# A change to a kernel

A Trainium2 kernel in Tile. Each change is traced through the code before it is run; then its result is given, and at the end why.

## The inputs

The reference program's inputs, by name, type and shape:

~~~text
x: float32 [1, 4096, 512]
ctx_1024: float32 [1, 3202, 512]
itok_BxS2_4_31999: int32 [1, 3202]
ctxb_2048x64: float32 [1, 3202, 64]
L0_xattn_A: float32 [64, 64]
L0_xattn_Bmat: float32 [512, 64]
L0_xattn_Cmat: float32 [64, 512]
L0_xattn_W_in: float32 [512, 512]
L0_xattn_b_in: float32 [512]
L0_xattn_W_qkv: float32 [1536, 512]
L0_xattn_b_qkv: float32 [1536]
L0_xattn_W_o: float32 [512, 512]
L0_xattn_b_o: float32 [512]
L0_xattn_W_prog: float32 [512, 64]
L0_xattn_b_prog: float32 [512]
L0_xattn_g1: float32 [512]
L0_xattn_beta1: float32 [512]
L0_xattn_g2: float32 [512]
L0_xattn_beta2: float32 [512]
~~~

## The kernel

This version passes the check below. Parts that the changes do not touch are left out, as marked.

~~~python
from contextlib import ExitStack
import concourse.bass as bass
import concourse.tile as tile
from concourse import mybir
from concourse.masks import make_identity
from concourse._compat import with_exitstack
F32 = mybir.dt.float32
BF16 = mybir.dt.bfloat16
I32 = mybir.dt.int32
AF = mybir.ActivationFunctionType
ALU = mybir.AluOpType
AX = mybir.AxisListType
PSUM = bass.MemoryType.PSUM
DRAM = bass.MemoryType.DRAM
T, S2, H, NH, HD, NS = 4096, 3202, 512, 8, 64, 64
P = 128
NC = H // P
NCH = 26
CK = 124
NDC = NCH // 2
GC = 4
QB = 512
# ... lines 23 to 29 stand in the diff
NCK = T // L // 2
TOL = 2.0**-21
def keys(c):
    return CK if c < GC else CK - 1
def key0(c):
    return c * (CK - 1) + min(c, GC)
@with_exitstack
def xattn_ssm_kernel(
    ctx: ExitStack,
    tc: tile.TileContext,
    x: bass.AP,
    ctx_in: bass.AP,
    ctxb: bass.AP,
    at: bass.AP,
    bmat: bass.AP,
    cmat: bass.AP,
    w_in: bass.AP,
    b_in: bass.AP,
    wqkv_t: bass.AP,
    b_qkv: bass.AP,
    wo_t: bass.AP,
    b_o: bass.AP,
    wprog_t: bass.AP,
    b_prog: bass.AP,
    g1: bass.AP,
    beta1: bass.AP,
    g2: bass.AP,
    beta2: bass.AP,
    out: bass.AP,
):
# ... lines 60 to 67 stand in the diff
    make_identity(nc, ident)
    ones = const.tile([P, HD], F32, name="ones")
    nc.vector.memset(ones, 1.0)
    neg_half = const.tile([P, 1], F32, name="neg_half")
    nc.gpsimd.memset(neg_half, -0.5)
    g1s = const.tile([P, NC], F32, name="g1s")
    be1s = const.tile([P, NC], F32, name="be1s")
    g2s = const.tile([P, NC], F32, name="g2s")
    be2s = const.tile([P, NC], F32, name="be2s")
    bqkv = const.tile([P, 3 * NC], F32, name="bqkv")
    for t, src in ((g1s, g1), (be1s, beta1), (g2s, g2), (be2s, beta2), (bqkv, b_qkv)):
        nc.sync.dma_start(t, src)
    wc = const.tile([P, NC, NS], F32, name="wc")
    bu = const.tile([P, 1], F32, name="bu")
    rowb = const.tile([P, H], F32, name="rowb")
    modb = const.tile([P, H], F32, name="modb")
    a_t = const.tile([P, P], F32, name="a_t")
    nc.vector.memset(a_t, 0.0)
    actx = ctx.enter_context(ExitStack())
    kv = actx.enter_context(tc.tile_pool(name="kv", bufs=1))
    wq = kv.tile([P, NC, H], F32, name="wq")
    wo = kv.tile([P, NC, H], F32, name="wo")
    ln = actx.enter_context(tc.tile_pool(name="ln", bufs=2))
    def normalize(xt, n, name, later=False):
        st = ln.tile([P, nc.vector.BN_STATS_DIM], F32, tag="st", name=f"st_{name}")
        nc.vector.bn_stats(st[:n], xt[:n])
        mv = ln.tile([P, nc.vector.BN_AGGR_DIM], F32, tag="mv", name=f"mv_{name}")
        nc.vector.bn_aggr(mv[:n], st[:n])
        ve = ln.tile([P, 1], F32, tag="ve", name=f"ve_{name}")
        nc.gpsimd.tensor_scalar(ve[:n], mv[:n, 1:2], EPS, None, ALU.add)
        rstd = ln.tile([P, 1], F32, tag="rstd", name=f"rstd_{name}")
        nc.gpsimd.tensor_tensor(rstd[:n], ve[:n], neg_half[:n], ALU.pow)
        nmr = ln.tile([P, 1], F32, tag="nmr", name=f"nmr_{name}")
        nc.gpsimd.tensor_scalar(
            nmr[:n], mv[:n, 0:1], rstd[:n], -1.0, ALU.mult, ALU.mult
        )
        def scaled():
            xh = ln.tile([P, H], F32, tag="xh", name=f"xh_{name}")
            nc.scalar.activation(
                xh[:n], xt[:n], AF.Identity, bias=nmr[:n], scale=rstd[:n]
            )
            return xh
        return scaled if later else scaled()
    def transposes(pool, tag, xh, n, name):
        tp = pool.tile([P, NC, P], F32, tag=tag, name=f"tp_{name}")
        for c in range(NC):
            nc.tensor.transpose(
                tp[:, c, :n], xh[:n, c * P : (c + 1) * P], ident[:n, :n]
            )
        return tp[:, :, :n]
    prep = ExitStack()
    kps = prep.enter_context(tc.tile_pool(name="kps", bufs=2, space=PSUM))
    wp = prep.enter_context(tc.tile_pool(name="wkv", bufs=1))
    cin = prep.enter_context(tc.tile_pool(name="cin", bufs=3))
    ctp = prep.enter_context(tc.tile_pool(name="cT", bufs=2))
    wk = wp.tile([P, NC, H], F32, name="wk")
    wv = wp.tile([P, NC, H], F32, name="wv")
    wsrc = wqkv_t.rearrange("(c p) o -> p c o", p=P)
    nc.scalar.dma_start(wk, wsrc[:, :, H : 2 * H])
    nc.scalar.dma_start(wv, wsrc[:, :, 2 * H : 3 * H])
    nc.scalar.dma_start(wq, wsrc[:, :, 0:H])
    nc.scalar.dma_start(wo, wo_t.rearrange("(c p) o -> p c o", p=P))
    bias = const.tile([P, 3 * NC], F32, name="bias")
    for k, w in ((1, wk), (2, wv), (0, wq)):
        pb = kps.tile([P, 512], F32, tag="t", name=f"pb_{k}")
        for o in range(NC):
            for i in range(NC):
                nc.tensor.matmul(
                    pb[:, o : o + 1],
                    w[:, i, o * P : (o + 1) * P],
                    be1s[:, i : i + 1],
                    start=(i == 0),
                    stop=(i == NC - 1),
                )
        nc.vector.tensor_tensor(
            bias[:, k * NC : (k + 1) * NC],
            pb[:, :NC],
            bqkv[:, k * NC : (k + 1) * NC],
            ALU.add,
        )
        for i in range(NC):
            nc.vector.tensor_scalar(
                w[:, i, :], w[:, i, :], g1s[:, i : i + 1], None, ALU.mult
            )
    nc.vector.tensor_scalar(bias[:, :NC], bias[:, :NC], HD**-0.5, None, ALU.mult)
    for g in range(0, NCH, GC):
        chunks = range(g, min(g + GC, NCH))
        k0 = key0(g)
        n_g = sum(keys(c) for c in chunks)
        ct = ctp.tile([P, NC, GC * CK], F32, tag="ct", name=f"ct_{g}")
        for c in chunks:
            n, o = keys(c), key0(c) - k0
            xt = cin.tile([CK, H], F32, tag="cx", name=f"cx_{c}")
            nc.sync.dma_start(xt[:n], ctx_in[key0(c) : key0(c) + n, :])
            xh = normalize(xt, n, f"c{c}")
            copy = nc.vector.tensor_copy if c % 2 else nc.scalar.copy
            copy(ct[:, :, o : o + n], transposes(kps, "t", xh, n, f"c{c}"))
            pv = kps.tile([P, 512], F32, tag="v", name=f"pv_{c}")
            for i in range(NC):
                nc.tensor.matmul(
                    pv[:n, :H],
                    ct[:, i, o : o + n],
                    wv[:, i, :],
                    start=(i == 0),
                    stop=(i == NC - 1),
                )
# ... lines 174 to 180 stand in the diff
            for i in range(NC):
                nc.tensor.matmul(
                    pk[:, :n_g],
                    wk[:, i, hp * P : (hp + 1) * P],
                    ct[:, i, :n_g],
                    start=(i == 0),
                    stop=(i == NC - 1),
                )
            ks = cin.tile([P, GC * CK], F32, tag="ks", name=f"ks_{g}_{hp}")
# ... lines 190 to 198 stand in the diff
    ps_s = lctx.enter_context(tc.tile_pool(name="ps_s", bufs=2, space=PSUM))
    ps_b = lctx.enter_context(tc.tile_pool(name="ps_b", bufs=1, space=PSUM))
    ps_o = lctx.enter_context(tc.tile_pool(name="ps_o", bufs=1, space=PSUM))
    with tc.tile_pool(name="prep", bufs=1) as pp:
        for k in (0, NS):
            nc.scalar.dma_start(a_t[k : k + NS, k : k + NS], at)
        win = pp.tile([P, NC, H], F32, name="win")
        nc.scalar.dma_start(win, w_in.rearrange("(c p) i -> p c i", p=P))
        bm = pp.tile([P, NC, NS], F32, name="bm")
        nc.scalar.dma_start(bm, bmat.rearrange("(c p) s -> p c s", p=P))
        bi = pp.tile([P, NC], F32, name="bi")
        nc.scalar.dma_start(bi, b_in)
        pb = ps_o.tile([P, 512], F32, tag="o", name="pb")
        for c in range(NC):
            nc.tensor.matmul(
                pb[:NS, 0:1], bm[:, c, :], bi[:, c : c + 1], start=(c == 0), stop=False
            )
        for i in range(NC):
            pw = ps_m.tile([P, 512], F32, tag="m", name=f"pw_{i}")
            for c in range(NC):
                nc.tensor.matmul(
                    pw[:, :NS],
                    win[:, c, i * P : (i + 1) * P],
                    bm[:, c, :],
                    start=(c == 0),
                    stop=(c == NC - 1),
                )
            nc.vector.tensor_copy(wc[:, i, :], pw[:, :NS])
        for i in range(NC):
            nc.tensor.matmul(
                pb[:NS, 0:1], wc[:, i, :], be2s[:, i : i + 1], start=False, stop=(i == NC - 1)
            )
        for k in (0, NS):
            nc.vector.tensor_copy(bu[k : k + NS], pb[:NS, 0:1])
        for i in range(NC):
            nc.vector.tensor_scalar(
                wc[:, i, :], wc[:, i, :], g2s[:, i : i + 1], None, ALU.mult
            )
        cb = pp.tile([CK, NCH, NS], F32, name="cb")
        a = GC * CK
        nc.scalar.dma_start(
            cb[:, :GC, :], ctxb[:a, :].rearrange("(c p) d -> p c d", p=CK)
        )
        nc.scalar.dma_start(
            cb[: CK - 1, GC:, :], ctxb[a:, :].rearrange("(c p) d -> p c d", p=CK - 1)
        )
        wp_t = pp.tile([NS, H], F32, name="wp_t")
        nc.scalar.dma_start(wp_t, wprog_t)
        bp = pp.tile([1, 2, H], F32, name="bp")
        nc.scalar.dma_start(bp[:, 0, :], b_prog)
        nc.scalar.dma_start(bp[:, 1, :], b_o.rearrange("(a h) -> a h", a=1))
        pm = ps_m.tile([P, 512], F32, tag="m", name="pm")
        for c in range(NCH):
            n = keys(c)
            nc.tensor.matmul(
                pm[:NS, 0:1],
                cb[:n, c, :],
                ones[:n, 0:1],
                start=(c == 0),
                stop=(c == NCH - 1),
            )
        mean = pp.tile([NS, 1], F32, name="mean")
        nc.vector.tensor_scalar(mean, pm[:NS, 0:1], 1.0 / S2, None, ALU.mult)
        ones_row = pp.tile([1, P], F32, name="ones_row")
        nc.vector.memset(ones_row, 1.0)
        def rows(dst, k, name, terms):
            pr = ps_m.tile([P, 512], F32, tag="m", name=f"pr_{name}")
            for i, (left, right) in enumerate(terms):
                nc.tensor.matmul(
                    pr[0:1, :], left, right, start=(i == 0), stop=(i == len(terms) - 1)
                )
            row = pp.tile([1, H], F32, name=f"row_{name}")
            nc.vector.tensor_tensor(row, pr[0:1, :], bp[:, k, :], ALU.add)
            pmod = ps_m.tile([P, 512], F32, tag="m", name=f"pmod_{name}")
            nc.tensor.matmul(pmod, ones_row, row, start=True, stop=True)
            nc.vector.tensor_copy(dst, pmod)
        rows(modb, 0, "mod", [(mean, wp_t)])
        rows(
            rowb,
            1,
            "o",
            [
                (bias[:, 2 * NC + c : 2 * NC + c + 1], wo[:, c, :])
                for c in range(NC)
            ],
        )
    xp_ = actx.enter_context(tc.tile_pool(name="xp", bufs=2))
    xnp = actx.enter_context(tc.tile_pool(name="xnp", bufs=2))
    qp = actx.enter_context(tc.tile_pool(name="qp", bufs=6))
# ... lines 288 to 366 stand in the diff
                        tp[:, a, b, :],
# ... lines 368 to 417 stand in the diff
                )
        if w["last"] and c in PE_SUMS:
            if c == PE_SUMS[0]:
                w["pd"] = ps_m.tile([P, 512], F32, tag="m", name=f"pd_{w['name']}")
            sums(w["pd"], t, n, c == PE_SUMS[0], False)
    def sums(pd, t, n, start, stop):
        for b in range(2):
            for a in range(2):
                nc.tensor.matmul(
                    pd[a * HD : (a + 1) * HD, :QU],
                    ones[:n],
                    t[:n, a, b, :],
# ... lines 430 to 439 stand in the diff
            nc.vector.reciprocal(
                rd[:, t * P : (t + 1) * P], w["pd"][:, t * P : (t + 1) * P]
# ... lines 442 to 472 stand in the diff
                rb[:, t * P : (t + 1) * P],
# ... lines 474 to 519 stand in the diff
            for c in range(NC):
# ... lines 521 to 622 stand in the diff
    outr = out.rearrange("(v c j) o -> v j c o", v=2, j=L)
    done = (NQB - 1) * QB // L - NCK
    rows = {}
    def fetch(v, j, c0, c1, name):
        if (v, j) not in rows or c0 == 0:
            rows[v, j] = tp_.tile([P, H], F32, tag="row", name=f"row_{name}_{v}_{j}", bufs=2 * L)
        t = rows[v, j][c0:c1]
        nc.sync.dma_start(t, x1r[v, j, c0:c1])
        if c0 == 0:
            nc.gpsimd.tensor_tensor(t, t, modb[:c1], ALU.add)
    tails = [project(NQB - 1, (t,), (tp_, NT, NT)) for t in range(NT)]
    for g in tails:
        next(g)
    for j in range(L):
        fetch(0, j, 0, NCK, "c")
        fetch(1, j, 0, done, "c")
    while tails:
        for g in list(tails):
            if next(g, None) is None:
                tails.remove(g)
    for j in range(L):
        fetch(1, j, done, NCK, "c")
    sp = tp_
    c2 = sp.tile([P, H], F32, name="c2")
    for k in (0, NS):
        nc.scalar.dma_start(c2[k : k + NS], cmat)
    a_half = sp.tile([P, P], F32, name="a_half")
    nc.vector.tensor_scalar(a_half, a_t, 0.5, None, ALU.mult)
    thp = ctx.enter_context(tc.tile_pool(name="thp", bufs=2))
    ps_z = ctx.enter_context(tc.tile_pool(name="ps_z", bufs=3, space=PSUM))
    ps_y = ctx.enter_context(tc.tile_pool(name="ps_y", bufs=3, space=PSUM))
    us = sp.tile([P, NCK], F32, name="us")
    nc.vector.memset(us[:, 0:1], 0.0)
    nc.vector.tensor_copy(us[:, 1:], u[:, L - 1, : NCK - 1])
    nc.vector.tensor_copy(us[NS:, 0:1], u[:NS, L - 1, NCK - 1 :])
    he = [sp.tile([P, NCK], F32, name=f"he{i}") for i in range(2)]
    h = sp.tile([P, L, NCK], F32, name="h")
    ok = sp.tile([P, NCK], F32, name="ok")
    def move(dst, t):
        nc.vector.tensor_copy(dst[:, 1:], t[:, : NCK - 1])
        nc.vector.tensor_copy(dst[NS:, 0:1], t[:NS, NCK - 1 :])
    def sweep(first, start, name, each=None):
        banks = {}
        for j in range(first, L):
            q = j // 4
            if q not in banks:
                z = ps_z.tile([P, 4, NCK], F32, tag="z", name=f"z_{name}_{q}")
                if q:
                    nc.tensor.matmul(
                        z, a_t, u[:, 4 * q - 1 : 4 * q + 3, :], start=True, stop=True
                    )
                else:
                    nc.tensor.matmul(z[:, 0, :], a_t, us, start=True, stop=True)
                    nc.tensor.matmul(
                        z[:, 1:, :], a_t, u[:, :3, :], start=False, stop=True,
                        skip_group_check=True,
                    )
                banks[q] = z
            zj = banks[q][:, j % 4, :]
            before = h[:, j - 1, :] if j > first else start
            if before is not None:
                nc.tensor.matmul(
                    zj, a_half, before, start=False, stop=True, skip_group_check=True
                )
            th = thp.tile([P, NCK], F32, tag="th", name=f"th_{name}_{j}")
            nc.scalar.activation(th, zj, AF.Tanh, scale=0.5)
            nc.vector.scalar_tensor_tensor(h[:, j, :], th, 1.0, zj, ALU.add, ALU.mult)
            if each is not None:
                each(j)
    def output(j, name):
        s = thp.tile([P, NCK], F32, tag="st", name=f"st_{name}_{j}")
        nc.vector.scalar_tensor_tensor(s, h[:, j, :], 0.5, u[:, j, :], ALU.mult, ALU.add)
        pys = []
        for v in range(2):
            r = slice(v * NS, (v + 1) * NS)
            py = ps_y.tile([P, H], F32, tag="y", name=f"py_{name}_{j}_{v}")
            pys.append(py)
            nc.tensor.matmul(py, s[r], c2[r], start=True, stop=True)
        for v, py in enumerate(pys):
            y = rows[v, j]
            nc.vector.tensor_tensor(y, py, y, ALU.add)
# ... lines 704 to 711 left out
    top = sp.tile([P, 1], F32, name="top")
    nc.vector.tensor_reduce(
        top, h[:, L - 1, :], AX.X, ALU.max, apply_absolute_value=True
    )
    nc.vector.tensor_scalar(top, top, TOL, None, ALU.mult)
    df = sp.tile([P, NCK], F32, name="df")
    move(he[0], h[:, L - 1, :])
    nc.vector.tensor_tensor(df, he[0], he[1], ALU.subtract)
    nc.vector.tensor_scalar(ok, df, top, None, ALU.is_le)
    nc.vector.tensor_scalar(df, df, -1.0, None, ALU.mult)
    nc.vector.tensor_scalar(df, df, top, None, ALU.is_le)
    nc.vector.tensor_tensor(ok, ok, df, ALU.mult)
    bad = sp.tile([P, 1], F32, name="bad")
    nc.vector.tensor_reduce(bad, ok, AX.X, ALU.add, negate=True)
    nc.vector.tensor_scalar(bad, bad, float(NCK), None, ALU.add)
    pbad = ps_y.tile([P, H], F32, tag="y", name="pbad")
# ... lines 728 to 763 left out
def kernel(**inputs):
# ... lines 765 to 771 left out
    for name, lay in _INS:
# ... lines 773 to 775 left out
        args.append(
            nc.dram_tensor(
                f"in_{name}_dram", a.shape, _mybir.dt.from_np(a.dtype), kind="ExternalInput"
            ).ap()
        )
    args.append(nc.dram_tensor("out_dram", (T, H), F32, kind="ExternalOutput").ap())
# ... lines 782 to 784 left out
    return r.results[0]["out_dram"].reshape(1, T, H)
~~~

## The check

Each version is built for the chip and then run in the instruction-level simulator with its race detector on. The run must end, and the outputs must be finite and agree with the reference within bounds. A version can fail by a data race, a semaphore race, a deadlock, NaN or inf, wrong values, a read of memory that it has not written, or a refusal by the build. The simulator fills memory that was never written with NaN and refuses most reads of bytes that still belong to an earlier tile. Tile gives a tile its slot at its first write; tiles of one tag take their slots in the order in which the code first writes them, while other ready work may be reordered; a deadlock over slots is found when the kernel is built.

## Change 1, to the kernel above

~~~diff
--- before.py
+++ after.py
@@ -23,7 +23,8 @@
 NQB = T // QB
 NT = QB // P
 QU = QB // 2
-LAG = 3
+NSL = -(-NDC // 2)
+LAG = 1
 EPS = 1e-5
 L = 16
 WARM = 8
@@ -60,8 +61,8 @@
     nc = tc.nc
     dram = ctx.enter_context(tc.tile_pool(name="dram", bufs=1, space=DRAM))
     x1d = dram.tile([T, H], F32, name="x1d")
-    kd = dram.tile([NC, NDC, P, 2 * CK], F32, name="kd")
-    vd = dram.tile([NC, NDC, CK, 2, P], F32, name="vd")
+    kd = dram.tile([NC, P, S2], F32, name="kd")
+    vd = dram.tile([NC, NSL, CK, GC, P], F32, name="vd")
     const = ctx.enter_context(tc.tile_pool(name="const", bufs=1))
     u = const.tile([P, L, NCK], F32, name="u")
     ident = const.tile([P, P], F32, name="ident")
@@ -174,7 +175,7 @@
             vs = cin.tile([CK, NC, P], F32, tag="vs", name=f"vs_{c}")
             nc.scalar.copy(vs[:n], pv[:n, :H])
             nc.sync.dma_start(
-                vd[:, c // 2, :n, c % 2, :].rearrange("h p d -> p h d"), vs[:n]
+                vd[:, c // GC, :n, c % GC, :].rearrange("h p d -> p h d"), vs[:n]
             )
         for hp in range(NC):
             pk = kps.tile([P, 512], F32, tag="k", name=f"pk_{g}_{hp}", bufs=3)
@@ -190,9 +191,7 @@
             nc.scalar.activation(
                 ks[:, :n_g], pk[:, :n_g], AF.Identity, bias=bias[:, NC + hp : NC + hp + 1]
             )
-            for c in chunks[::2]:
-                n, o = 2 * keys(c), key0(c) - k0
-                nc.sync.dma_start(kd[hp, c // 2, :, :n], ks[:, o : o + n])
+            nc.sync.dma_start(kd[hp, :, k0 : k0 + n_g], ks[:, :n_g])
     prep.close()
     ps_m = actx.enter_context(tc.tile_pool(name="ps_m", bufs=2, space=PSUM))
     lctx = ExitStack()
@@ -288,79 +287,91 @@
     accp = actx.enter_context(tc.tile_pool(name="accp", bufs=2))
     op = actx.enter_context(tc.tile_pool(name="op", bufs=6))
     small = actx.enter_context(tc.tile_pool(name="small", bufs=2))
-    kp = lctx.enter_context(tc.tile_pool(name="kp", bufs=NDC))
-    sp_ = lctx.enter_context(tc.tile_pool(name="sp_", bufs=NDC + LAG + 4))
+    kp = lctx.enter_context(tc.tile_pool(name="kp", bufs=4))
+    sp_ = lctx.enter_context(tc.tile_pool(name="sp_", bufs=NSL + LAG + 2))
     qt, o_t = {}, {}
     def queries(Q):
-        xns = []
-        for half in range(2):
-            xn = xnp.tile([P, NC, QU], F32, tag="xn", name=f"xn_{Q}_{half}")
-            xns.append(xn)
-            for t in range(NT // 2):
-                r = Q * QB + half * QU + t * P
-                xt = xp_.tile([P, H], F32, tag="x", name=f"x_{r}", bufs=3)
-                nc.sync.dma_start(xt, x[r : r + P, :])
-                yield False
-                scaled = normalize(xt, P, f"x{r}", later=True)
-                yield False
-                yield False
-                xh = scaled()
-                yield False
-                tp = transposes(ps_m, "m", xh, P, f"x{r}")
-                yield True
-                nc.scalar.copy(xn[:, :, t * P : (t + 1) * P], tp)
-                yield False
-                yield False
+        xns = [
+            xnp.tile([P, NC, QU], F32, tag="xn", name=f"xn_{Q}_{half}") for half in range(2)
+        ]
+        def load(t):
+            r = Q * QB + t * P
+            xt = xp_.tile([P, H], F32, tag="xq", name=f"x_{r}")
+            nc.sync.dma_start(xt, x[r : r + P, :])
+            return xt
+        xt = load(0)
+        yield "head"
+        for t in range(NT):
+            scaled = normalize(xt, P, f"x{Q}_{t}", later=True)
+            yield "head"
+            yield "head"
+            xh = scaled()
+            if t + 1 < NT:
+                xt = load(t + 1)
+            yield "pe"
+            tp = transposes(ps_m, "m", xh, P, f"x{Q}_{t}")
+            yield "head"
+            k = t % (NT // 2) * P
+            nc.scalar.copy(xns[t // (NT // 2)][:, :, k : k + P], tp)
         for hp in range(NC):
-            pq = ps_m.tile([P, 512], F32, tag="m", name=f"pq_{Q}_{hp}")
             for half in range(2):
+                yield "pe"
+                pq = ps_m.tile([P, QU], F32, tag="m", name=f"pq_{Q}_{hp}_{half}")
                 for i in range(NC):
                     nc.tensor.matmul(
-                        pq[:, half * QU : (half + 1) * QU],
+                        pq,
                         wq[:, i, hp * P : (hp + 1) * P],
                         xns[half][:, i, :],
                         start=(i == 0),
                         stop=(i == NC - 1),
                     )
-            yield True
-            t = qp.tile([P, QB], F32, tag="q", name=f"q_{Q}_{hp}")
-            nc.scalar.activation(
-                t, pq, AF.Identity, bias=bias[:, hp : hp + 1], scale=HD**-0.5
-            )
-            qt[Q, hp] = t
-            yield False
+                yield "head"
+                if half == 0:
+                    qt[Q, hp] = qp.tile([P, QB], F32, tag="q", name=f"q_{Q}_{hp}")
+                nc.scalar.activation(
+                    qt[Q, hp][:, half * QU : (half + 1) * QU],
+                    pq,
+                    AF.Identity,
+                    bias=bias[:, hp : hp + 1],
+                    scale=HD**-0.5,
+                )
+    def pairs(k):
+        return range(2 * (k % NSL), min(2 * (k % NSL) + 2, NDC))
+    def part(w, c):
+        return w["s"][c // 2][:, :, c % 2 * 2 : c % 2 * 2 + 2, :]
     def scores(w, c):
         n, q = keys(2 * c), w["q"]
         s = ps_s.tile([P, 2, 2, QU], F32, tag="s", name=f"s_{w['name']}_{c}")
         for b in range(2):
             for a in range(2):
                 r = slice(a * HD, (a + 1) * HD)
-                nc.tensor.matmul(
-                    s[:n, a, b, :],
-                    kts[(*w["at"][:2], c)][r, b * n : (b + 1) * n],
-                    q[r],
-                    start=True,
-                    stop=True,
-                )
-        t = sp_.tile([CK, 2, 2, QU], F32, tag="s", name=f"p_{w['name']}_{c}")
-        w["s"][c] = t
-        w["ps"] = s
-        nc.scalar.copy(t[:n], s[:n])
+                o = (c % 2 * 2 + b) * n
+                nc.tensor.matmul(
+                    s[:n, a, b, :], kts[w["i"], c // 2][r, o : o + n], q[r],
+                    start=True, stop=True,
+                )
+        w["ps"][c] = s
+    def keep(w, c):
+        n = keys(2 * c)
+        if c % 2 == 0:
+            w["s"][c // 2] = sp_.tile(
+                [CK, 2, 4, QU], F32, tag="s", name=f"p_{w['name']}_{c // 2}"
+            )
+        nc.scalar.copy(part(w, c)[:n], w["ps"][c][:n])
     def running(w, c):
-        n, s = keys(2 * c), w["ps"]
+        n, s = keys(2 * c), w["ps"].pop(c)
         if c == 0:
-            w["top"] = w["s"][0]
             return
-        before = w["top"]
+        before = w.get("top")
         if c == 1:
+            before = part(w, 0)
             w["top"] = accp.tile([CK, 2, 2, QU], F32, tag="top", name=f"top_{w['name']}")
         nc.vector.tensor_tensor(w["top"][:n], s[:n], before[:n], ALU.max)
-    def maximum(w):
-        m = small.tile([P, 2, 2], F32, tag="m", name=f"m_{w['name']}")
-        tps = []
+    def spread(w):
+        w["tt"] = []
         for t in range(2):
             tp = ps_m.tile([P, 2, 2, CK], F32, tag="m", name=f"tt_{w['name']}_{t}")
-            tps.append(tp)
+            w["tt"].append(tp)
             for a in range(2):
                 for b in range(2):
                     nc.tensor.transpose(
@@ -368,50 +379,59 @@
                         w["top"][:, a, b, t * P : (t + 1) * P],
                         ident[:CK, :CK],
                     )
-        yield
+    def reduce(w):
+        w["m"] = small.tile([P, 2, 2], F32, tag="m", name=f"m_{w['name']}")
         for t in range(2):
             nc.vector.tensor_reduce(
-                m[:, t, :], tps[t].rearrange("p a b k -> p a (b k)"), AX.X, ALU.max
-            )
-        yield
+                w["m"][:, t, :],
+                w["tt"][t].rearrange("p a b k -> p a (b k)"),
+                AX.X,
+                ALU.max,
+            )
+    def maximum(w):
         mb = ps_b.tile([P, 2, QU], F32, tag="b", name=f"mb_{w['name']}")
         w["mb"] = mb
         for t in range(2):
             for a in range(2):
                 nc.tensor.transpose(
                     mb[:CK, a, t * P : (t + 1) * P],
-                    m[:, t, a : a + 1].to_broadcast([P, CK]),
+                    w["m"][:, t, a : a + 1].to_broadcast([P, CK]),
                     ident,
                 )
-    def subtract(w, c):
-        n, t = keys(2 * c), w["s"][c]
+    def kept(w, k):
+        cs = pairs(k)
+        n, m = keys(2 * cs[0]), 2 * len(cs)
+        return w["s"][k % NSL][:n, :, :m, :], n, m
+    def subtract(w, k):
+        t, n, m = kept(w, k)
         nc.vector.tensor_tensor(
-            t[:n],
-            t[:n],
-            w["mb"][:n].unsqueeze(2).to_broadcast([n, 2, 2, QU]),
+            t,
+            t,
+            w["mb"][:n].unsqueeze(2).to_broadcast([n, 2, m, QU]),
             ALU.subtract,
         )
-    def weights(w, c):
-        n, t = keys(2 * c), w["s"][c]
-        nc.scalar.activation(t[:n], t[:n], AF.Exp)
-        if w["last"] and c in PE_SUMS:
-            return
-        before = w.get("acc")
-        if before is None:
-            w["acc"] = t
-            return
-        if c == 1:
-            w["acc"] = accp.tile([CK, 2, 2, QU], F32, tag="acc", name=f"acc_{w['name']}")
-        nc.gpsimd.tensor_tensor(w["acc"][:n], t[:n], before[:n], ALU.add)
+    def weights(w, k):
+        t, n, m = kept(w, k)
+        nc.scalar.activation(t, t, AF.Exp)
+        for c in pairs(k):
+            if c == 0 or w["last"] and c in PE_SUMS:
+                continue
+            before = w.get("acc")
+            if c == 1:
+                before = part(w, 0)
+                w["acc"] = accp.tile(
+                    [CK, 2, 2, QU], F32, tag="acc", name=f"acc_{w['name']}"
+                )
+            nc.gpsimd.tensor_tensor(w["acc"][:n], part(w, c)[:n], before[:n], ALU.add)
     def product(w, c):
-        n, t = keys(2 * c), w["s"].pop(c)
+        n, t = keys(2 * c), part(w, c)
         if c == 0:
             w["po"] = ps_o.tile([P, 2, QU], F32, tag="o", name=f"po_{w['name']}")
         for b in range(2):
             for a in range(2):
                 nc.tensor.matmul(
                     w["po"][a * HD : (a + 1) * HD, 0, :],
-                    vts[(*w["at"][:2], c)][:n, b, a * HD : (a + 1) * HD],
+                    vts[w["i"], c // 2][:n, c % 2 * 2 + b, a * HD : (a + 1) * HD],
                     t[:n, a, b, :],
                     start=(c == 0 and b == 0),
                     stop=(c == NDC - 1 and b == 1),
@@ -430,10 +450,14 @@
                     start=(start and b == 0),
                     stop=(stop and b == 1),
                 )
+    def output_of(w):
+        Q, hp, half = w["at"]
+        if half == 0:
+            o_t[Q, hp] = op.tile([P, QB], F32, tag="o", name=f"o_{Q}_{hp}")
+        w["o"] = o_t[Q, hp][:, half * QU : (half + 1) * QU]
+        nc.scalar.copy(w["o"], w["po"][:, 0, :])
     def finish_last(w):
-        Q, hp, half = w["at"]
-        o = o_t[Q, hp][:, half * QU : (half + 1) * QU]
-        nc.scalar.copy(o, w["po"][:, 0, :])
+        o = w["o"]
         sums(w["pd"], w["acc"], CK, False, True)
         rd = op.tile([P, QU], F32, tag="rd", name="rd_last", bufs=1)
         for t in range(2):
@@ -442,31 +466,25 @@
             )
         nc.vector.tensor_tensor(o, o, rd, ALU.mult)
     def finish(w):
-        Q, hp, half = w["at"]
-        name = w["name"]
-        if half == 0:
-            o_t[Q, hp] = op.tile([P, QB], F32, tag="o", name=f"o_{Q}_{hp}")
-        o = o_t[Q, hp][:, half * QU : (half + 1) * QU]
-        nc.scalar.copy(o, w["po"][:, 0, :])
-        acc = w["acc"]
+        name, acc, o = w["name"], w["acc"], w["o"]
         both = accp.tile([CK, 2, QU], F32, tag="both", name=f"both_{name}", bufs=1)
         nc.gpsimd.tensor_tensor(both, acc[:, :, 0, :], acc[:, :, 1, :], ALU.add)
-        yield False
-        yield False
+        yield "head"
+        yield "head"
+        yield "pe"
         pd = ps_m.tile([P, 2, 2, CK], F32, tag="m", name=f"pd_{name}")
         for t in range(2):
             for a in range(2):
                 nc.tensor.transpose(
                     pd[:, t, a, :], both[:, a, t * P : (t + 1) * P], ident[:CK, :CK]
                 )
-        yield True
+        yield "head"
         rd = small.tile([P, 2, 2], F32, tag="rd", name=f"rd_{name}")
         nc.vector.tensor_reduce(rd, pd, AX.X, ALU.add)
         nc.vector.reciprocal(rd, rd)
         wide = op.tile([P, 2, 2, HD], F32, tag="rd", name=f"wide_{name}", bufs=1)
         nc.scalar.copy(wide, rd.unsqueeze(3).to_broadcast([P, 2, 2, HD]))
-        yield False
-        yield False
+        yield "pe"
         rb = ps_m.tile([P, 512], F32, tag="m", name=f"rb_{name}")
         for t in range(2):
             nc.tensor.transpose(
@@ -474,46 +492,46 @@
                 wide[:, t].rearrange("p a d -> p (a d)"),
                 ident,
             )
-        yield True
+        yield "head"
         nc.vector.tensor_tensor(o, o, rb[:, :QU], ALU.mult)
-        yield False
-    def project(Q, tiles=range(NT), pools=None):
-        xp, n_x, n_t = pools or (xp_, 3, 1)
+    def project(Q, tiles, pools=None):
+        xp, n_x, n_t = pools or (xp_, 2, 1)
+        cols = [slice(k, k + QU) for k in (0, QU)] if pools is None else [slice(0, H)]
         for t in tiles:
             r = Q * QB + t * P
             xt = xp.tile([P, H], F32, tag="x", name=f"xr_{r}", bufs=n_x)
             nc.sync.dma_start(xt, x[r : r + P, :])
-            yield False
+            yield "head"
             nc.gpsimd.tensor_tensor(xt, xt, rowb, ALU.add)
-            pa = ps_m.tile([P, H], F32, tag="m", name=f"pa_{r}")
-            for c in range(NC):
-                nc.tensor.matmul(
-                    pa,
-                    o_t[Q, c][:, t * P : (t + 1) * P],
-                    wo[:, c, :],
-                    start=(c == 0),
-                    stop=(c == NC - 1),
-                )
-            yield True
             x1 = xp.tile([P, H], F32, tag="x1", name=f"x1_{r}")
-            nc.vector.tensor_tensor(x1, pa, xt, ALU.add)
+            for k in cols:
+                yield "pe"
+                pa = ps_m.tile([P, H], F32, tag="m", name=f"pa_{r}_{k.start}")[:, k]
+                for c in range(NC):
+                    nc.tensor.matmul(
+                        pa,
+                        o_t[Q, c][:, t * P : (t + 1) * P],
+                        wo[:, c, k],
+                        start=(c == 0),
+                        stop=(c == NC - 1),
+                    )
+                yield "head"
+                nc.vector.tensor_tensor(x1[:, k], pa, xt[:, k], ALU.add)
             scaled = normalize(x1, P, f"y{r}", later=True)
             xs = x1
             if Q == NQB - 1:
                 nc.gpsimd.tensor_tensor(xt, x1, modb, ALU.add)
                 xs = xt
-            yield False
-            yield False
-            yield False
+            yield "head"
+            yield "head"
             xh = scaled()
-            yield False
             nc.sync.dma_start(x1d[r : r + P, :], xs)
+            yield "pe"
             tp = transposes(ps_m, "m", xh, P, f"y{r}")
-            yield True
+            yield "head"
             xn = xp.tile([P, NC, P], F32, tag="xn2", name=f"xn2_{r}", bufs=n_t)
             nc.scalar.copy(xn, tp)
-            yield False
-            yield False
+            yield "pe"
             half, c0 = divmod(r // L, NCK)
             hs = slice(half * NS, (half + 1) * NS)
             pu = ps_m.tile([P, P], F32, tag="m", name=f"pu_{r}")
@@ -521,102 +539,107 @@
                 nc.tensor.matmul(
                     pu[hs], wc[:, c, :], xn[:, c, :], start=(c == 0), stop=(c == NC - 1)
                 )
-            yield True
-            nc.vector.tensor_scalar(
+            yield "head"
+            nc.scalar.activation(
                 u[hs, :, c0 : c0 + P // L].rearrange("s j c -> s c j"),
                 pu[hs].rearrange("s (c j) -> s c j", j=L),
-                bu[hs],
-                None,
-                ALU.add,
-            )
-            yield False
+                AF.Identity,
+                bias=bu[hs],
+            )
+        done_blocks.append(Q)
     kts, vts = {}, {}
-    def load_k(i, c):
-        Q, hp, half = units[i]
-        if half == 0:
-            t = kp.tile([P, 2 * CK], F32, tag="k", name=f"k_{Q}_{hp}_{c}")
-            n = 2 * keys(2 * c)
-            nc.sync.dma_start(t[:, :n], kd[hp, c, :, :n])
-            kts[Q, hp, c] = t
-    def load_v(i, c):
-        Q, hp, half = units[i]
-        if half == 0:
-            t = kp.tile([CK, 2, P], F32, tag="v", name=f"v_{Q}_{hp}_{c}")
-            n = keys(2 * c)
-            nc.sync.dma_start(t[:n], vd[hp, c, :n])
-            vts[Q, hp, c] = t
+    def load_k(k):
+        hp, n = units[k // NSL][1], keys(2 * pairs(k)[0]) * 2 * len(pairs(k))
+        t = kp.tile([P, 4 * CK], F32, tag="k", name=f"k_{k}")
+        k0 = key0(4 * (k % NSL))
+        nc.sync.dma_start(t[:, :n], kd[hp, :, k0 : k0 + n])
+        kts[k // NSL, k % NSL] = t
+    def load_v(k):
+        hp, n, m = units[k // NSL][1], keys(2 * pairs(k)[0]), 2 * len(pairs(k))
+        t = kp.tile([CK, 4, P], F32, tag="v", name=f"v_{k}")
+        nc.sync.dma_start(t[:n, :m], vd[hp, k % NSL, :n, :m])
+        vts[k // NSL, k % NSL] = t
     units = [(Q, hp, half) for Q in range(NQB) for hp in range(NC) for half in range(2)]
-    steps = [(i, c) for i in range(len(units)) for c in range(NDC)]
-    AHEAD = 4
+    NU = len(units)
+    AHEAD = 2
     PE_SUMS = range(2, NDC, 2)
-    ws, first, rest = {}, [], []
-    held = {}
-    def at(k):
-        if 0 <= k < len(steps):
-            return ws[steps[k][0]], steps[k][1]
-    def background(more=True):
-        for k, g in enumerate((first, rest)):
-            for again in range(2):
-                if not g or not (more or held.get(k)):
-                    break
-                was = held.get(k)
-                held[k] = next(g[0], None)
-                if held[k] is None:
-                    g.pop(0)
-                    continue
-                if not was:
-                    break
+    ws, done_blocks = {}, []
+    beside = {k: [] for k in ("finish", "a", "b", "queries")}
+    turn = ["a", "b", "queries"]
+    waits = {}
+    def advance(k, what):
+        if not beside[k] or waits.get(k, "head") != what:
+            return False
+        waits[k] = next(beside[k][0], None)
+        if waits[k] is None:
+            beside[k].pop(0)
+            waits.pop(k)
+        return True
+    def unit(k):
+        return ws[k // NSL] if 0 <= k < NU * NSL else None
     for _ in queries(0):
         pass
     with tc.manual_schedule():
-        for g in range(AHEAD):
-            load_k(*steps[g])
-        for g in range(len(steps) + NDC + LAG + 2):
-            b = g - NDC - LAG
-            if g + AHEAD < len(steps):
-                load_k(*steps[g + AHEAD])
-            if 0 <= b + AHEAD < len(steps):
-                load_v(*steps[b + AHEAD])
-            if g < len(steps):
-                i, c = steps[g]
+        for k in range(AHEAD):
+            load_k(k)
+        for g in range(NU * NSL + NSL + LAG + 1):
+            e, v = g - NSL - LAG, g - NSL - LAG - 1
+            kind = g % NSL
+            if g + AHEAD < NU * NSL:
+                load_k(g + AHEAD)
+            if 0 <= v + AHEAD < NU * NSL:
+                load_v(v + AHEAD)
+            for k in beside:
+                advance(k, "head")
+            if g < NU * NSL and kind == 0:
+                i = g // NSL
                 Q, hp, half = units[i]
-                if c == 0:
-                    ws[i] = dict(
-                        name=f"{Q}_{hp}_{half}", at=units[i], s={}, last=i == len(units) - 1,
-                        q=qt[Q, hp][:, half * QU : (half + 1) * QU],
-                    )
-                    if (hp, half) == (1, 1) and Q + 1 < NQB:
-                        rest.append(queries(Q + 1))
-            now, prev, sub, exp, mul = at(g), at(g - 1), at(b), at(b - 1), at(b - 2)
-            ends = {k: at(g - k)[0] for k in (1, 2, 3) if at(g - k) and at(g - k)[1] == NDC - 1}
-            if 3 in ends and sub:
-                subtract(*sub)
-            if prev:
-                running(*prev)
-            if exp:
-                weights(*exp)
-            if now:
-                scores(*now)
-            if 3 not in ends and sub:
-                subtract(*sub)
-            if 2 in ends:
-                next(ends[2]["max"])
-            if mul:
-                product(*mul)
-                if mul[0]["last"] and mul[1] == NDC - 1:
-                    finish_last(mul[0])
-                elif mul[1] == NDC - 1:
-                    first.append(finish(mul[0]))
-                    if mul[0]["at"][1:] == (NC - 1, 1):
-                        rest.insert(0, project(mul[0]["at"][0]))
-            if 3 in ends:
-                next(ends[3]["max"], None)
-            background(more=1 not in ends)
-            if 1 in ends:
-                ends[1]["max"] = maximum(ends[1])
-                next(ends[1]["max"])
-        while first or rest:
-            background()
+                ws[i] = dict(
+                    i=i, name=f"{Q}_{hp}_{half}", at=units[i], s={}, ps={}, last=i == NU - 1,
+                    q=qt[Q, hp][:, half * QU : (half + 1) * QU],
+                )
+                if (hp, half) == (1, 0) and Q + 1 < NQB:
+                    beside["queries"].append(queries(Q + 1))
+            w, we, wv = unit(g), unit(e), unit(v)
+            if w:
+                for c in pairs(g):
+                    scores(w, c)
+            if we:
+                subtract(we, e)
+            ended = unit(g - NSL) if kind == 0 else None
+            if ended:
+                spread(ended)
+                reduce(ended)
+            if w:
+                for c in pairs(g):
+                    keep(w, c)
+                for c in pairs(g):
+                    running(w, c)
+            if wv:
+                for c in pairs(v):
+                    product(wv, c)
+                if NDC - 1 in pairs(v):
+                    output_of(wv)
+            if we:
+                weights(we, e)
+            if wv and NDC - 1 in pairs(v):
+                if wv["last"]:
+                    finish_last(wv)
+                else:
+                    beside["finish"].append(finish(wv))
+                    if wv["at"][1:] == (NC - 1, 1):
+                        for k in range(2):
+                            beside["ab"[k]].append(project(wv["at"][0], range(k, NT, 2)))
+            if ended:
+                maximum(ended)
+            if kind:
+                advance("finish", "pe")
+                for k in turn:
+                    if advance(k, "pe"):
+                        turn.remove(k)
+                        turn.append(k)
+                        break
+        assert not any(beside.values())
     lctx.close()
     tp_ = ctx.enter_context(tc.tile_pool(name="tp_", bufs=1))
     x1r = x1d.rearrange("(v c j) o -> v j c o", v=2, j=L)
~~~

### Trace

1. Hunks in order.
 - Constants: `NSL` = 7, `LAG` 3→1.
 - DRAM: `kd` becomes [4,128,3202], `vd` [4,7,124,4,128]; their stores follow.
 - Pools: `kp` 13→4 bufs, `sp_` 20→10 larger tiles.
 - `queries`: new tag "xq", half-width `pq`, "head"/"pe" yields.
 - `scores`/`keep`/`running`: two pairs share one SBUF tile.
 - `spread`/`reduce`/`maximum` split up; `subtract`/`weights`/`product` work by slab.
 - `output_of` split out; `finish` and `project` re-phased, the `u` write moves to ScalarE.
 - Loads now run per unit; the driver has four generators, two of them `project`.

2. Key indexing. Chunks 0-3 have 124 keys and 4-25 have 123: 496 + 2706 = 3202. Slab 0 loads 2·2·124 = 496 columns from 0. Slab 1 loads 492 from `key0(4)` = 496. Slab 6 has `pairs` = range(12,13): 246 columns from 24·123+4 = 2956, ending at 3202. The stores `kd[hp, :, k0 : k0 + n_g]` cover exactly these. For `vd`, chunk 25 goes to slab 6, index 1, and `load_v(6)` takes `:123, :2`. Nothing unwritten is read.

3. Partial tiles. Slab 6 of `sp_` writes only `part` columns 0:2. `kept` gives m = 2, so exp and subtract stay inside. `top` and `acc` get all 124 rows at c = 1 (n = 124); later pairs update 123. `spread` and `both` therefore read written rows.

4. Slots for the main stream. At g, `keep` writes slab g, while products run on v = g−9 (7+1+1). Live slabs g−9..g make 10, the new `bufs`. Slab g−10 was consumed by `product` in iteration g−1, and its `acc` reads came before that. `load_k(g+2)` needs the slot of slab g−2, already scored; `load_v(v+2)` needs v−2, already multiplied. `load_v(0)` occurs at g = 7, before its use at g = 9.

5. Space. `sp_`: 20·4096 = 81920 B before, 10·8192 = 81920 B now. `kp`: 13·(992+1024) = 26208 B before, 4·(1984+2048) = 16128 B now. "x" loses 2 KiB and "xq" adds 4 KiB. The net is smaller. PSUM: `ps_s` 2·2 banks, `ps_m` 2, `ps_b` 1, `ps_o` 1 = 8.

6. Is `mb` (one buffer) overwritten early? At g = 7(i+1), e = 7i−1 is the last slab of unit i−1; `subtract` precedes `maximum(ended)`. At the next g, e = 7i uses unit i's new `mb`. `top` was completed by `running` at g−1. Closed by `if ended: maximum(ended)`.

7. `ps_m` with two slots. A "pe" phase writes one tile and its next phase is "head", run for every generator at the start of the following iteration. At most `finish` plus one of `turn` write per iteration: two. At kind 0 no "pe" runs, so `spread` finds both slots evacuated and `reduce` drains them.
 For the final unit, `pd` is held from g = 7·NU+3. `finish` of the unit before starts at 7·NU+2 and writes one tile at +4 and one at +5, each drained at the next head. No other generator remains, so two suffice. The assertion on `beside` holds.

8. Is `qt[Q+1,0]` ready, and are the 6 "q" slots enough? `queries` is appended 14 iterations into a 56-iteration block. Its fifth "pe" writes hp 0 half 0 near iteration 31, before 56. The third and fourth new q tiles come after iterations 14 and 28, when old hp 0 and hp 1 are fully scored. Closed.

9. Does `project` read `o_t` before `finish` scales it? Both are appended at block iteration 8. `finish` ends at 13 (heads 9, 10, 11; "pe" 11; head and "pe" 12; head 13). Generators a and b first take tiles 0 and 1, half 0, finished a unit earlier. Tiles 2 and 3 (half 1) start multiplying at 20. The six "o" slots first need an old tile back at iteration 43; the last output matmul is near 26.

10. Two `project`s and `queries` share `ln` with two bufs. By hand, turn [a,b,q]: a normalizes at 13, b at 14; a scales at 15 and transposes at 15; b scales and transposes at 16; q normalizes at 16 and scales at 18. Second tiles: a normalizes 25, q 26; a scales 27 before b normalizes 27. `xh` of q lives 28-29 and of b 29-30. Never three at once. The order returns to [a,b,q] by iteration 35, so blocks repeat.

11. `xn2` has `n_t` = 1, yet a and b both use it. a copies at head 16. At 16 the "pe" turn goes to b's transposes, so a's `pu` comes at "pe" 17. b's copy is at head 17, before that in code order. Does this block for ever?
 ScalarE would wait at b's copy. TensorE in iteration 17 first issues `scores`, whose PSUM was freed by `keep` and `running` of 16, then `product`, whose exp was in 16. Kind 3 has no `spread` and no `finish` step. Then a's `pu` takes the second `ps_m` slot (b's `tp` holds the first) and reads a's `xn2`, which frees it.
 The second tiles repeat this: a copies at 28, b at head 31, a's `pu` at "pe" 31, again kind 3. With per-engine order the wait resolves in the same iteration. Only a scheduler that fixes one total order across engines would see a cycle; the printed lines do not show how `manual_schedule` treats this.

12. Tails: four generators over two `ps_m` slots, outside the manual schedule. `pa2` needs `pa0` drained into `x1`. `x1` has one buffer in `tp_`, and its release needs bn_stats, the `modb` add and `scaled`. `xh` 0 and 1 fit two slots; draining `pa2` admits `tp0`, which frees `xh_0` for tile 2. The chain advances.

13. Operand legality. The `u` write is an ACTIVATE with a per-partition bias `bu[hs]`, PSUM in and SBUF out, on matching partitions; the Trainium skill's ScalarE page allows per-partition bias operands and PSUM operands. `subtract` and `running` each have one PSUM input, within the PSUM page's limit of one for VectorE. GpSimdE touches only SBUF. In `scores`, row tiles a = 0,1 lie 2 KiB apart, hence in different banks, as that page requires.

14. Sums. For the last unit, even c from 2 go through `pd` and odd c plus 0 through `acc`; `finish_last` adds `acc` last. Each key is counted once.

15. Weighing. Values, indices, space and PSUM close. The riskiest access is `nc.scalar.copy(xn, tp)` into the single `xn2` slot with two projects in flight. It is released by `pu` later in the same iteration on TensorE, which does not depend on the blocked copy. A pass is the likelier forecast; a slot deadlock at build is the main alternative.

Verdict before the run: it passes the check (chance of passing: 60 in 100).

### Result

The version passed the check. It also gave the right result on a Trainium2 chip.

## Why change 1 passed

A near version deadlocked:

~~~text
DeadlockException: Deadlock detected!
Tile q_1_3_2232 (needed by I-2233, InstActivation from kernel.py::331) is waiting for a slot of tag 'q' of pool 'qp' (bufs=6); all of that tag's slots are held by q_0_1_1389, q_0_2_1402, q_0_3_1415, q_1_0_1952, q_1_1_2037, q_1_2_2109.
Tile k_29_2342 (needed by I-2343, InstDMACopy from kernel.py::555) is waiting for a slot of tag 'k' of pool 'kp' (bufs=4); all of that tag's slots are held by k_25_2188, k_26_2228, k_27_2266, k_28_2303.
Tile s_0_1_1_8_2271 (needed by I-2272, InstMatmult from kernel.py::349) is waiting for a slot of tag 's' of pool 'ps_s' (bufs=2); all of that tag's slots are held by s_0_1_1_6_2234, s_0_1_1_7_2239.
[cut]
~~~

From that version to this one:

~~~diff
--- before.py
+++ after.py
@@ -599,5 +599,5 @@
                     q=qt[Q, hp][:, half * QU : (half + 1) * QU],
                 )
-                if (hp, half) == (0, 0) and Q + 1 < NQB:
+                if (hp, half) == (1, 0) and Q + 1 < NQB:
                     beside["queries"].append(queries(Q + 1))
             w, we, wv = unit(g), unit(e), unit(v)
~~~

The place the near version's message names first is the `qp` pool: six "q" slots, four tiles per block (`NC` = 4). `q_1_0` and `q_1_1` take the spare two; `q_1_2` needs `q_0_0` back and `q_1_3` needs `q_0_1`. Unit (0,1,1) scores `q_0_1` through iteration 27 (3·7+6).

The line that keeps it right is `if (hp, half) == (1, 0) and Q + 1 < NQB:`. It appends `queries(1)` at iteration 14. Counted by hand, the `q_1_3` activation then comes at head 38, after 27.

With `(0, 0)` the same count from iteration 0 puts it at 24. The message agrees. `I-2233`, the activation for `q_1_3`, waits while `q_0_1` is held, and the waiting score tile `s_0_1_1_8` belongs to iteration 25. Heads precede `keep`, and inside `with tc.manual_schedule():` each engine issues its instructions in the order in which the code writes them. So, in the written per-engine order of `tc.manual_schedule()`, `keep` of `s_0_1_1_6` and `s_0_1_1_7` likely sits behind `I-2233`, pairs 8 to 12 cannot be scored, and `q_0_1` is not released. That is a cycle, which Tile finds at build.

The deciding rule, from code and message: the slot a generator waits for must be freed by work that needs nothing queued behind the waiting instruction on its engine.

The single `xn2` slot under two `project` generators also holds: a's `pu` is issued in the iteration of b's copy, and TensorE does not need that copy first.

The trace in hindsight. The forecast was right. Step 8 decided it: it fixes the append at 14 and the returns of the old hp 0 and hp 1 tiles by iterations 14 and 28. The near version's message names that pool and tag. Step 15 ranked `xn2` as riskiest; step 11's count for it (copies at 17 and 31, `pu` in the same iterations) recounts correctly. 

The pass settles step 11's open doubt about `manual_schedule` for this code, and step 12's tail chain, which was argued rather than counted. Step 7 relies on the printed tail of `product`.

To carry over. When a background generator is started earlier or later in a software-pipelined loop, count the iteration at which each of its tiles first needs a recycled slot, and compare it with the last read of the old tile, including reads held up by work queued behind that write on the same engine.
